# A change to a kernel

A Trainium2 kernel in raw Bass. Each change is traced through the code before it is run; then its result is given, and at the end why.

## The inputs

From the reference program:

~~~python
kernel_name = 'mk_seq_preln_d1_jaxref_r4_0d9228'
~~~

The reference program's inputs, by name, type and shape:

~~~text
L0_attn_x: float32 [2, 2048, 256]
L0_attn_Wq: float32 [256, 256]
L0_attn_bq: float32 [256]
L0_attn_Wk: float32 [256, 256]
L0_attn_bk: float32 [256]
L0_attn_Wv: float32 [256, 256]
L0_attn_bv: float32 [256]
L0_attn_Wo: float32 [256, 256]
L0_attn_bo: float32 [256]
L0_attn_nrope_freq: float32 [1]
L0_ffn_gate_w: float32 [8, 256]
L0_ffn_w_up: float32 [8, 768, 256]
L0_ffn_w_down: float32 [8, 256, 384]
L0_ffn_sg_gate: float32 [384, 256]
L0_ffn_sg_up: float32 [384, 256]
L0_ffn_sg_down: float32 [256, 384]
~~~

## The kernel

This version passes the check below. Parts that the changes do not touch are left out, as marked.

~~~python
import concourse.bass as bass
from concourse import mybir
from contextlib import ExitStack
import numpy as np
def add_ffn_kernel(nc, x, wq, bq, wk, bk, wv, bv, wo, bo, freq, gate_t, experts, out):
    F32, F16, I32, U32 = mybir.dt.float32, mybir.dt.float16, mybir.dt.int32, mybir.dt.uint32
    ALU, ACT, AX = mybir.AluOpType, mybir.ActivationFunctionType, mybir.AxisListType
    ds = bass.ds
    P = 128
    N, D = x.shape
    B, H, HD = 2, 4, 64
    T = N // B
    NT, TB = N // P, T // P
    KD = D // P
    QB = 512
    NQ = T // QB
    NK = T // P
    HP = H // 2
    NBLK = B * NQ * HP
    RH = HD // 4
    EPS = 1e-5
    AHEAD = 1
    ROW = 2 + 2 * D
    WS = 16.0
    XS_ = 32.0
    NE, FF = 9, 384
    UPW = KD * 2 * FF
    DNW = 3 * D
    EARLY = 6
    CH = 2 * FF
    MT = 256
    SHARED_TILES = N // MT
    S1 = 12
    SLOT_TILES = 2 * N // MT + 7
    SDT = (10000.0 - (1.0 - 17 / 100.0) * 10000.0) * 2.0
    MINB = (1.0 - 17 / 100.0) * 10000.0
    ROT = 2.0 * np.pi / (T - 1)
    ctx = ExitStack()
    with ctx:
        def sb(name, shape, dt):
            return ctx.enter_context(nc.sbuf_tensor(name, shape, dt))
        def sem(name):
            return ctx.enter_context(nc.semaphore(name))
# ... lines 44 to 46 left out
        UPC, DNC = NE * UPW * 2, NE * DNW * 2
# ... lines 48 to 50 left out
        xs = xrow[:, :, 2:ROW]
# ... lines 52 to 55 left out
        V = wide[:, UP16 + 4 * QK16:].bitcast(F32).rearrange("p (t d) -> p t d", t=TB)
# ... lines 57 to 61 left out
        pvraw = sb("pvraw", [P, QB], F32)
        recip = sb("recip", [P, QB], F32)
        OT = sb("OT", [P, HP, QB], F32)
        stage = sb("stage", [P, 2, CH], F32)
        wqkv = sb("wqkv", [P, 2, KD, 3 * D], F16)
        wo_sb = sb("wo_sb", [P, KD, D], F32)
# ... lines 68 to 87 left out
        def slot(base, s, n):
            return ring[:, base + s * n:base + (s + 1) * n]
# ... lines 90 to 107 left out
        slots = nc.dram_tensor("slots", (SLOT_TILES * MT, ROW), F16, kind="Internal").ap()
        ytok = nc.dram_tensor("ytok", (2 * N + SLOT_TILES * MT, D), F32, kind="Internal").ap()
        qlo = [accp[:, s, 0:128].bitcast(F16).rearrange("p (h c) -> p h c", h=H) for s in range(2)]
        psum = ctx.enter_context(nc.psum_tensor("psum", [P, 8, 512], F32))
        banks = [psum[:, i, :] for i in range(8)]
        def half(i):
            return banks[i].bitcast(F16)
        def spair(s):
            return psum[:, 2 * s:2 * s + 2, :]
# ... lines 117 to 122 left out
        def upc(m, part):
            return w_up[:, ds(m * (4 * FF) + part * 2 * FF, 2 * FF)]
# ... lines 125 to 129 left out
        qkv_ready = sem("qkv_ready"); qk_ready = sem("qk_ready"); v_ready = sem("v_ready")
        ra_ready = sem("ra_ready"); rope_done = sem("rope_done")
        hi_done = sem("hi_done"); qlo_done = sem("qlo_done"); tr_q = sem("tr_q"); tr_k = sem("tr_k")
        q_stored = sem("q_stored"); k_stored = sem("k_stored")
        a_ready = sem("a_ready"); max_done = sem("max_done"); m8_done = sem("m8_done")
        negm = sem("negm"); mT_ready = sem("mT_ready"); mrow = sem("mrow")
        s_ready = sem("s_ready"); exp_done = sem("exp_done"); pv_done = sem("pv_done")
        pacc = sem("pacc"); dacc = sem("dacc"); accp_free = sem("accp_free")
        den_ready = sem("den_ready"); recip_done = sem("recip_done"); pv_copied = sem("pv_copied")
        ot_ready = sem("ot_ready"); wo_ready = sem("wo_ready"); wo_added = sem("wo_added")
        bo_added = sem("bo_added"); st_in = [sem(f"st_in{s}") for s in range(2)]; wh_done = sem("wh_done"); wl_done = sem("wl_done")
        z_out = sem("z_out"); e_out = sem("e_out"); done = sem("done"); g_in = sem("g_in")
        st2 = sem("st2"); rs2 = sem("rs2"); xn2_ready = sem("xn2_ready"); hi2 = sem("hi2"); lo2 = sem("lo2")
        t2_ready = sem("t2_ready"); xf_ready = sem("xf_ready"); lg_ready = sem("lg_ready"); top_v = sem("top_v")
        top_i = sem("top_i"); lg_kept = sem("lg_kept"); rch = sem("rch"); cnt_in = sem("cnt_in"); cnt = sem("cnt"); ew = sem("ew")
        placed = sem("placed"); routed = sem("routed"); w2_in = [sem(f"w2_in{s}") for s in range(4)]; w2h = sem("w2h"); w2l = sem("w2l")
        scat = [sem(f"scat{h}") for h in range(2)]; xr_in = [sem(f"xr_in{s}") for s in range(2)]; xtT = sem("xtT"); xte = sem("xte")
        g_ready = sem("g_ready"); u_ready = sem("u_ready"); silu = sem("silu"); h_ready = sem("h_ready")
        hh_ready = sem("hh_ready"); hl_ready = sem("hl_ready"); y_ready = sem("y_ready"); y_read = sem("y_read")
        y_out = [sem(f"y_out{s}") for s in range(2)]; gat = [sem(f"gat{g}") for g in range(SHARED_TILES)]; ids_set = sem("ids_set"); ids_kept = sem("ids_kept"); ids_moved = sem("ids_moved")
        weighed = sem("weighed"); comb = [[sem(f"comb_{n}{k}") for k in range(2)] for n in ("pool", "dve")]
        NORM, SPLIT, TURNX, PROJ, SPLITQK, STORE = 5, 4, 3, 2, 1, 0
        def reused(k):
            return not (isinstance(k, int) and k < 2)
        def schedule(e, b, *stages):
            def tick(k):
                for ahead, stage_ in stages:
                    if 0 <= k + ahead < TB:
                        stage_(b, k + ahead, (k + ahead) % 2)
            for k in range(-NORM, 0):
                tick(k)
            with e.Fori(0, (TB - NORM) // 2) as i:
                for j in range(2):
                    for ahead, stage_ in stages:
                        stage_(b, i * 2 + j + ahead, (j + ahead) % 2)
            for k in range((TB - NORM) // 2 * 2, TB):
                tick(k)
        def row_sums(dve, t):
            nc.vector.bn_stats(stats[:, ds(t, 1), :].rearrange("p a n -> p (a n)"),
                               xres[:, ds(t, 1), :].rearrange("p a d -> p (a d)")).then_inc(sums_done, 1)
        def moments(dve, t, c):
            st, mu, va = stats[:, ds(t, TB), :], mean[:, ds(t, TB)], var[:, :]
            dve.wait_ge(sums_done, c * TB + TB)
            nc.vector.tensor_tensor(dm[:, :], st[:, :, 1], st[:, :, 4], ALU.subtract).then_inc(mom, 1)
            nc.vector.tensor_tensor(mu, st[:, :, 1], st[:, :, 4], ALU.add).then_inc(mom, 1)
            nc.vector.tensor_tensor(va, st[:, :, 2], st[:, :, 5], ALU.add).then_inc(mom, 1)
            dve.wait_ge(mom, c * 7 + 3)
            nc.vector.tensor_tensor(dm[:, :], dm[:, :], dm[:, :], ALU.mult).then_inc(mom, 1)
            nc.vector.tensor_scalar(mu, mu, 0.5, None, ALU.mult).then_inc(mom, 1)
            dve.wait_ge(mom, c * 7 + 5)
            nc.vector.scalar_tensor_tensor(out=va, in0=dm[:, :], scalar=D / 4.0, in1=va,
                                           op0=ALU.mult, op1=ALU.add).then_inc(mom, 1)
            dve.wait_ge(mom, c * 7 + 6)
            nc.vector.tensor_scalar(va, va, 1.0 / D, EPS, ALU.mult, ALU.add).then_inc(mom, 1)
        def moments_root(act, c):
            act.wait_ge(mom, c * 7 + 7)
            nc.scalar.activation(var[:, :], var[:, :], ACT.Sqrt).then_inc(root, 1)
        def moments_end(dve, t, c):
            dve.wait_ge(root, c * 3 + 1)
            nc.vector.reciprocal(var[:, :], var[:, :]).then_inc(root, 1)
            dve.wait_ge(root, c * 3 + 2)
            nc.vector.tensor_copy(rstd[:, ds(t, TB)], var[:, :]).then_inc(root, 1)
            dve.wait_ge(root, c * 3 + 3)
        ROWS = [1, 2, 3, 3, 3, 3, 3, 3, 3, 3, 3, 2, 0, 0, 0, 0]
        OUT0, OUT1, TURN = 6, 9, 13
        def rows_of(kt):
            return list(range(sum(ROWS[:kt]), sum(ROWS[:kt + 1])))
        def blocks(e, b, prologue, block, last):
            n = b * (NQ * HP)
            prologue(n, b)
            block(n, b, 0, 0, (0, 1), False, None)
            with e.Fori(0, NQ - 1) as q:
                m = b * (2 * NQ - 2) + q * 2
                block(n + q * 2 + 1, b, q, 1, (q + 1, 0), False, m)
                block(n + q * 2 + 2, b, q + 1, 0, (q + 1, 1), True, m + 1)
            block(n + 2 * NQ - 1, b, NQ - 1, 1, None, False, None)
            last(n, b)
# ... lines 207 to 209 left out
        def _(sp):
            def rows(c):
                sp.dma_start(xres[:, 8 * c:8 * c + 8, :],
                             x[c * 1024:(c + 1) * 1024, :].rearrange("(t p) d -> p t d", p=P)).then_inc(x_in[c // 2], 16)
# ... lines 214 to 216 left out
            rows(2), rows(3)
            sp.dma_start(wo_sb[:, :, :], wo.rearrange("(k p) n -> p k n", p=P)).then_inc(k_in, 16)
            sp.dma_start(gate[:, :, :], gate_t.rearrange("(k p) e -> p k e", p=P)).then_inc(g_in, 16)
            sp.wait_ge(pset, 13)
# ... lines 221 to 237 left out
        def _(pool):
            pool.memset(idf[:, :], 0.0).then_inc(pset, 1)
            pool.memset(idh[:, :], 0.0).then_inc(pset, 1)
            pool.iota(jpos[:, 0:RH], pattern=[[1, RH]], base=0, channel_multiplier=0,
                      allow_small_or_imprecise_dtypes=True).then_inc(pset, 1)
            pool.iota(jpos[:, RH:RH + TB], pattern=[[P, TB]], base=0, channel_multiplier=1,
                      allow_small_or_imprecise_dtypes=True).then_inc(pset, 1)
            pool.wait_ge(pset, 4)
            for m in (idf, idh):
                pool.affine_select(out=m[:, :], in_=m[:, :], compare_op=ALU.not_equal, fill=1.0,
                                   base=0, pattern=[[-1, P]], channel_multiplier=1).then_inc(pset, 1)
            pool.memset(ones[:, :], 1.0).then_inc(pset, 1)
            pool.memset(mt[:, :, :].rearrange("p a c -> p (a c)").bitcast(U32), 0).then_inc(pset, 1)
            pool.wait_ge(pset, 8)
            pool.memset(K2[HD:P, :, :].rearrange("p a c -> p (a c)").bitcast(U32), 0).then_inc(pset, 1)
            pool.memset(Q2[HD:P, :, :].rearrange("p a c -> p (a c)").bitcast(U32), 0).then_inc(pset, 1)
            pool.wait_ge(pset, 10)
            pool.memset(K2[HD:HD + 1, :, :].rearrange("p a c -> p (a c)"), 1.0).then_inc(pset, 1)
            pool.wait_ge(pset, 11)
            pool.memset(zt[:, :].bitcast(U32), 0).then_inc(pset, 1)
            pool.iota(empty_ids, pattern=[[P, SLOT_TILES * MT // P]], base=2 * N, channel_multiplier=1).then_inc(pset, 1)
            pool.memset(tri[:, :], 1.0).then_inc(pset, 1)
# ... lines 260 to 270 left out
            def none(b, k, s):
                pass
            def rope(b, k, s):
                g = b * TB + k
                X = qk[s].rearrange("p (h c j) -> p h c j", h=2 * H, c=4)[:, :, 2:4, :]
                cb = cos[:, ds(k, 1), :].unsqueeze(2).broadcast_to([P, 2 * H, 2, RH])
                sbb = sin[:, ds(k, 1), :].unsqueeze(2).broadcast_to([P, 2 * H, 2, RH])
                pool.wait_ge(qk_ready, g + 1)
                pool.wait_ge(rope_done, (g) * 2 + AHEAD)
                pool.tensor_tensor(ra, X, cb, ALU.mult).then_inc(ra_ready, 1)
                pool.tensor_tensor(rb, X, sbb, ALU.mult).then_inc(ra_ready, 1)
                pool.wait_ge(ra_ready, (g + 1) * 2)
                pool.tensor_tensor(X[:, :, 0, :], ra[:, :, 0, :], rb[:, :, 1, :], ALU.subtract).then_inc(rope_done, 1)
                pool.tensor_tensor(X[:, :, 1, :], ra[:, :, 1, :], rb[:, :, 0, :], ALU.add).then_inc(rope_done, 1)
            def prologue(n, b):
                pool.wait_ge(xn_ready, b * TB + TB)
                bo4 = bo_sb[:, :].unsqueeze(1).broadcast_to([P, 4, D])
                for c in range(4):
                    xs = xres[:, ds(b * TB + 4 * c, 4), :]
                    pool.tensor_tensor(xs, xs, bo4, ALU.add).then_inc(bo_added, 1)
            def block(n, b, q, hp, nxt, add, m):
                pool.wait_ge(accp_free, n + 1)
                for j in range(1, 13):
                    pool.wait_ge(exp_done, n * NK + j + 1)
                    if j == 1:
                        pool.tensor_tensor(accp[:, :, :], Pr[:, 0, :, :], Pr[:, 1, :, :], ALU.add).then_inc(pacc, 1)
                    else:
                        pool.wait_ge(pacc, n * 12 + j - 1 + AHEAD)
                        pool.tensor_tensor(accp[:, :, :], accp[:, :, :], Pr[:, j % 4, :, :], ALU.add).then_inc(pacc, 1)
# ... lines 300 to 310 left out
        def _(act):
# ... lines 312 to 330 left out
            def s1(b, k, s):
                g = b * TB + k
                act.wait_ge(xn_ready, g + 1)
                if reused(k):
                    act.wait_ge(xtp_ready, g - 1)
                nc.scalar.activation(xh[s][:, 0, :], xn[s], ACT.Copy).then_inc(xhi_ready, 1)
            def s1b(b, k, s):
                g = b * TB + k
                act.wait_ge(xtp_ready, g + 1)
                if reused(k):
                    act.wait_ge(qkv_ready, g - 1)
                nc.scalar.activation(xT[s], xtp[s], ACT.Copy).then_inc(xt_ready, 1)
            def s3(b, k, s):
                g = b * TB + k
                act.wait_ge(rope_done, (g + 1) * 2 + AHEAD)
                qv = qk[s][:, 0:D].rearrange("p (h c) -> p h c", h=H)
                kv = qk[s][:, D:2 * D].rearrange("p (h c) -> p h c", h=H)
                nc.scalar.activation(qtok[s].rearrange("p h (a c) -> p h a c", a=2),
                                     qv.unsqueeze(2).broadcast_to([P, H, 2, HD]), ACT.Copy).then_inc(hi_done, 1)
                nc.scalar.activation(ktok[s][:, :, 0:HD], kv, ACT.Copy).then_inc(hi_done, 1)
            def s3b(b, k, s):
                g = b * TB + k
                act.wait_ge(tr_q, g + 1)
                nc.scalar.activation(Q1[:, :, ds(k * P, P)], q1ps, ACT.Copy).then_inc(q_stored, 1)
                nc.scalar.activation(Q2[0:HD, :, ds(k * P, P)], qlps, ACT.Copy).then_inc(q_stored, 1)
            def none(*a):
                pass
            def block(n, b, q, hp, nxt, add, m):
                for kt in range(NK):
                    act.wait_ge(s_ready, n * NK + kt + 1)
                    if kt == 0:
                        act.wait_ge(pacc, n * 12 + AHEAD)
                    elif kt < 3:
                        act.wait_ge(dacc, n * 3 + 1)
                    elif kt == 3:
                        act.wait_ge(dacc, n * 3 + 3)
                    else:
                        act.wait_ge(pacc, n * 12 + max(kt - 4, 1) + AHEAD)
                    nc.scalar.activation(Pr[:, kt % 4, :, :], spair(kt % 2), ACT.Exp, scale=HD ** -0.5).then_inc(exp_done, 1)
                    if kt == 5 and m is not None:
                        act.wait_ge(st_in[1 - hp], b * ((NQ - 1) * 16) + (q + (hp == 1)) * 16)
                        nc.scalar.activation(upc(m, 0), stage[:, 1 - hp, :], ACT.Copy, scale=XS_).then_inc(wh_done, 1)
                act.wait_ge(pv_done, n + 1)
                act.wait_ge(ot_ready, n + AHEAD)
                nc.scalar.activation(pvraw[:, :], pvps, ACT.Copy).then_inc(pv_copied, 1)
            with act.Fori(0, B) as b:
                schedule(act, b, (SPLIT, s1), (TURNX, s1b), (SPLITQK, s3), (STORE, s3b))
                blocks(act, b, none, block, lambda n, b: moments_root(act, b + 1))
        @block_.vector
        def _(dve):
            chain = [0]
            def link(ins, n=1):
                chain[0] += n
                ins.then_inc(dch, 1)
                dve.wait_ge(dch, chain[0])
# ... lines 386 to 399 left out
            PI = 3.1415925
            nc.vector.tensor_scalar(cos[:, :, :], ang, ROT / 2, PI, ALU.mult, ALU.min).then_inc(dch, 1)
            link(nc.vector.tensor_scalar(sin[:, :, :], ang, -ROT, float(np.pi), ALU.mult, ALU.add), 2)
            nc.vector.tensor_scalar(sin[:, :, :], sin[:, :, :], PI, -PI, ALU.min, ALU.max).then_inc(dch, 1)
            moments_end(dve, 0, 0)
            dve.wait_ge(w_high, 1)
# ... lines 406 to 414 left out
            def s1(b, k, s):
                g = b * TB + k
                if reused(k):
                    dve.wait_ge(xlo_ready, g - 1)
                nc.vector.tensor_scalar(xn[s], xres[:, ds(g, 1), :].rearrange("p a d -> p (a d)"),
                                        mean[:, ds(g, 1)], rstd[:, ds(g, 1)], ALU.subtract, ALU.mult).then_inc(xn_ready, 1)
            def s1b(b, k, s):
                g = b * TB + k
                dve.wait_ge(xhi_ready, g + 1)
                nc.vector.tensor_tensor(xh[s][:, 1, :], xn[s], xh[s][:, 0, :], ALU.subtract).then_inc(xlo_ready, 1)
            def s2(b, k, s):
                g = b * TB + k
                dve.wait_ge(qkv_ready, g + 1)
                if reused(k):
                    dve.wait_ge(qlo_done, (g - 1) * 2)
                nc.vector.scalar_tensor_tensor(out=qk[s], in0=banks[2 * s], scalar=1.0 / WS, in1=bias[:, 0:2 * D],
                                               op0=ALU.mult, op1=ALU.add).then_inc(qk_ready, 1)
                nc.vector.scalar_tensor_tensor(out=V[:, ds(k, 1), :].rearrange("p a d -> p (a d)"),
                                               in0=banks[2 * s + 1][:, 0:D], scalar=1.0 / WS,
                                               in1=bias[:, 2 * D:3 * D], op0=ALU.mult, op1=ALU.add).then_inc(v_ready, 1)
            def s3(b, k, s):
                g = b * TB + k
                dve.wait_ge(hi_done, (g + 1) * 2)
                qv = qk[s][:, 0:D].rearrange("p (h c) -> p h c", h=H)
                kv = qk[s][:, D:2 * D].rearrange("p (h c) -> p h c", h=H)
                nc.vector.tensor_tensor(qlo[s][:, :, :], qv, qtok[s][:, :, 0:HD], ALU.subtract).then_inc(qlo_done, 1)
                nc.vector.tensor_tensor(ktok[s][:, :, HD:P], kv, ktok[s][:, :, 0:HD], ALU.subtract).then_inc(qlo_done, 1)
            def s3b(b, k, s):
                g = b * TB + k
                dve.wait_ge(tr_k, g + 1)
                nc.vector.tensor_copy(K1[:, :, ds(k * P, P)], kps).then_inc(k_stored, 1)
                nc.vector.tensor_copy(K2[0:HD, :, ds(k * P, P)], kps[0:HD]).then_inc(k_stored, 1)
            def row_max(n, a):
                dve.wait_ge(a_ready, n * 32 + a + 1)
                nc.vector.tensor_reduce(mx[:, a // 4, a % 4:a % 4 + 1], banks[4 + a % 2][:, :], AX.X, ALU.max).then_inc(max_done, 1)
            def max_col(n):
                dve.wait_ge(max_done, (n + 1) * 32)
                nc.vector.tensor_reduce(m8[:, :], mx[:, :, :], AX.X, ALU.max).then_inc(m8_done, 1)
                dve.wait_ge(m8_done, n + 1)
                nc.vector.tensor_scalar(mt[:, :, HD:HD + 1], m8[:, :].unsqueeze(2), -1.0, None, ALU.mult).then_inc(negm, 1)
            def max_row(n, b, q, hp):
                dve.wait_ge(mT_ready, n + 1)
                nc.vector.tensor_copy(Q2[HD:HD + 1, 2 * hp:2 * hp + 2, ds(q * QB, QB)], mtps[HD:HD + 1]).then_inc(mrow, 1)
            def reciprocals(n, j):
                dve.wait_ge(den_ready, n + AHEAD)
                nc.vector.reciprocal(recip[:, j * P:(j + 1) * P], banks[7][:, j * P:(j + 1) * P]).then_inc(recip_done, 1)
            def normed(n, hp):
                dve.wait_ge(recip_done, n * 4 + AHEAD)
                dve.wait_ge(pv_copied, n + AHEAD)
                nc.vector.tensor_tensor(OT[:, hp, :], pvraw[:, :], recip[:, :], ALU.mult).then_inc(ot_ready, 1)
            def add_out(b, q, r):
                dve.wait_ge(wo_ready, (b * NQ + q) * 2 + r + 1)
                xs = xres[:, ds(b * TB + q * 4 + 2 * r, 2), :]
                nc.vector.tensor_tensor(xs, banks[7][:, :].rearrange("p (a d) -> p a d", a=2), xs, ALU.add).then_inc(wo_added, 1)
            def prologue(n, b):
                for a in range(32):
                    row_max(n, a)
                max_col(n)
                max_row(n, b, 0, 0)
            def block(n, b, q, hp, nxt, add, m):
                for kt in range(NK):
                    if kt < 4 and (hp or add):
                        reciprocals(n, kt)
# ... lines 478 to 487 left out
                    if hp and 8 <= kt < 12:
                        if kt == 8:
                            dve.wait_ge(x_in[1], 32)
                            dve.wait_ge(wo_added, b * (2 * NQ) + AHEAD)
                        row_sums(dve, b * -TB + (q * 4 + (TB + kt - 8)))
                    if hp and not nxt and kt == 12:
# ... lines 494 to 502 left out
                    if kt == 14:
                        dve.wait_ge(exp_done, n * NK + 15)
                        nc.vector.tensor_tensor(accd[:, :, :], Pr[:, 1, :, :], Pr[:, 2, :, :], ALU.add).then_inc(dacc, 1)
                        dve.wait_ge(pacc, n * 12 + 12 + AHEAD)
                        dve.wait_ge(dacc, n * 3 + 4)
                        nc.vector.tensor_tensor(accd[:, :, :], accd[:, :, :], accp[:, :, :], ALU.add).then_inc(dacc, 1)
                        dve.wait_ge(dacc, n * 3 + 5)
                        nc.vector.sem_inc(accp_free, 1)
                dve.wait_ge(exp_done, n * NK + 16)
                nc.vector.tensor_tensor(accd[:, :, :], accd[:, :, :], Pr[:, 3, :, :], ALU.add).then_inc(dacc, 1)
            def last(n, b):
                for j in range(4):
                    reciprocals(n + 8, j)
                normed(n + 8, 1)
                moments_end(dve, b * -TB + TB, b + 1)
                add_out(b, NQ - 1, 0)
                add_out(b, NQ - 1, 1)
            with dve.Fori(0, B) as b:
                schedule(dve, b, (NORM, s1), (SPLIT, s1b), (PROJ, s2), (STORE, s3b), (SPLITQK, s3))
                blocks(dve, b, prologue, block, last)
        @block_.tensor
        def _(pe):
            pe.sem_inc(den_ready, AHEAD)
            pe.wait_ge(pset, 18)
            pe.wait_ge(ln_ready, 1)
            pe.wait_ge(k_in, 16)
            def s1(b, k, s):
                g = b * TB + k
                pe.wait_ge(xlo_ready, g + 1)
                if reused(k):
                    pe.wait_ge(xt_ready, g - 1)
                for a in range(4):
                    m = nc.tensor.transpose(xtp[s][:, a, :], xh[s][:, a // 2, (a % 2) * P:(a % 2 + 1) * P], idh[:, :])
                m.then_inc(xtp_ready, 1)
            def s2(b, k, s):
                g = b * TB + k
                pe.wait_ge(xt_ready, g + 1)
                if reused(k):
                    pe.wait_ge(v_ready, g - 1)
                parts = [(xp, wp, c) for xp, wp in ((0, 0), (0, 1), (1, 0)) for c in range(KD)]
                for o, (bank, lo, hi) in enumerate(((2 * s, 0, 2 * D), (2 * s + 1, 2 * D, 3 * D))):
                    for j, (xp, wp, c) in enumerate(parts):
                        m = nc.tensor.matmul(banks[bank][:, 0:hi - lo], xT[s][:, 2 * xp + c, :], wqkv[:, wp, c, lo:hi],
                                             start=(j == 0), stop=(j == len(parts) - 1))
                m.then_inc(qkv_ready, 1)
            def s3(b, k, s):
                g = b * TB + k
                pe.wait_ge(qlo_done, (g + 1) * 2)
                pe.wait_ge(k_stored, g * 2 + AHEAD)
                for h in range(H):
                    m = nc.tensor.transpose(kps[:, h, :], ktok[s][:, h, :], idh[:, :])
                m.then_inc(tr_k, 1)
                pe.wait_ge(q_stored, g * 2 + AHEAD)
                for h in range(H):
                    nc.tensor.transpose(q1ps[:, h, :], qtok[s][:, h, :], idh[:, :])
                for h in range(H):
                    m = nc.tensor.transpose(qlps[:, h, :], qlo[s][:, h, :], idh[:, :])
                m.then_inc(tr_q, 1)
            def a_mm(n, q, hp, a):
                hh, qt, kc = a // 16, a // 4 % 4, a % 4
                h = 2 * hp + hh
                if a >= 2:
                    pe.wait_ge(max_done, n * 32 + a - 1)
                nc.tensor.matmul(banks[4 + a % 2][:, :], Q1[:, h, ds(q * QB + qt * P, P)], K1[:, h, kc * 512:(kc + 1) * 512],
                                 start=True, stop=True).then_inc(a_ready, 1)
            def m_turn(n):
                pe.wait_ge(negm, n + 1)
                for j in range(8):
                    m = nc.tensor.transpose(mtps[:, j // 4, (j % 4) * P:(j % 4 + 1) * P], mt[:, j, :], idh[:, :])
                m.then_inc(mT_ready, 1)
            def scores(n, q, hp, kt, between=None):
                for hh in range(2):
                    if hh and between:
                        between()
                    h = 2 * hp + hh
                    o = banks[2 * (kt % 2) + hh][:, :]
                    nc.tensor.matmul(o, K1[:, h, kt * P:(kt + 1) * P], Q1[:, h, ds(q * QB, QB)], start=True, stop=False)
                    m = nc.tensor.matmul(o, K2[:, h, kt * P:(kt + 1) * P], Q2[:, h, ds(q * QB, QB)], start=False, stop=True)
                m.then_inc(s_ready, 1)
            def sums(n):
                pe.wait_ge(dacc, n * 3 + 3)
                for hh in range(2):
                    m = nc.tensor.matmul(banks[7][hh * HD:(hh + 1) * HD, :], ones[:, :], accd[:, hh, :], start=True, stop=True)
                m.then_inc(den_ready, 1)
            def out_proj(b, q, r):
                for j in range(2):
                    c = 2 * r + j
                    for hp in range(HP):
                        m = nc.tensor.matmul(banks[7][:, j * D:(j + 1) * D], OT[:, hp, c * P:(c + 1) * P], wo_sb[:, hp, :],
                                             start=(hp == 0), stop=(hp == HP - 1))
                m.then_inc(wo_ready, 1)
            def prologue(n, b):
                pe.wait_ge(q_stored, (b + 1) * (2 * TB) + AHEAD)
                pe.wait_ge(k_stored, (b + 1) * (2 * TB) + AHEAD)
                for a in range(32):
                    a_mm(n, 0, 0, a)
                pe.wait_ge(wo_added, b * (2 * NQ) + AHEAD)
                m_turn(n)
                pe.wait_ge(mrow, n + 1)
                scores(n, 0, 0, 0)
                scores(n, 0, 0, 1)
            def block(n, b, q, hp, nxt, add, m):
                for kt in range(NK):
                    rows = rows_of(kt) if nxt else []
                    def next_row():
                        if rows:
                            a_mm(n + 1, nxt[0], nxt[1], rows.pop(0))
                    if add and kt == OUT0:
                        pe.wait_ge(ot_ready, n + AHEAD)
                        out_proj(b, q - 1, 0)
                    if add and kt == OUT1:
                        pe.wait_ge(wo_added, (b * NQ + q - 1) * 2 + 1 + AHEAD)
                        out_proj(b, q - 1, 1)
                    if nxt and kt == TURN:
                        if add:
                            pe.wait_ge(wo_added, (b * NQ + q) * 2 + AHEAD)
                        elif hp:
                            pe.wait_ge(recip_done, n * 4 + AHEAD)
                        m_turn(n + 1)
                    if kt:
                        next_row()
                    pe.wait_ge(exp_done, n * NK + kt + 1)
                    if kt == 0:
                        pe.wait_ge(pv_copied, n + AHEAD)
                    for hh in range(2):
                        h = 2 * hp + hh
# ... lines 629 to 636 left out
                        scores(n, q, hp, kt + 2, next_row)
                    elif nxt:
                        if kt == NK - 2:
                            pe.wait_ge(mrow, n + 2)
                        scores(n + 1, nxt[0], nxt[1], kt + 2 - NK, next_row)
                    while rows:
                        next_row()
            def last(n, b):
                sums(n + 8)
                pe.wait_ge(ot_ready, n + 8 + AHEAD)
                out_proj(b, NQ - 1, 0)
                pe.wait_ge(wo_added, (b * NQ + NQ - 1) * 2 + 1 + AHEAD)
                out_proj(b, NQ - 1, 1)
            with pe.Fori(0, B) as b:
                schedule(pe, b, (TURNX, s1), (PROJ, s2), (STORE, s3))
                blocks(pe, b, prologue, block, last)
        block_.__exit__(None, None, None)
        NP2 = NT // 2
        FIRST = TB // 3 + 1
        xn2 = [ring[:, (3 + s) * 2 * D:(4 + s) * 2 * D] for s in range(4)]
        xf = [(accp, accd)[s // 2][:, s % 2, :].rearrange("p (k c) -> p k c", k=2 * KD) for s in range(4)]
        st_w = [stage[:, 0, :], stage[:, 1, :], ring[:, 0:CH], ring[:, CH:2 * CH]]
        spare = [stage[:, :, :].rearrange("p a n -> p (a n)"), OT[:, :, :].rearrange("p a n -> p (a n)"),
                 wqkv[:, :, :, :].rearrange("p a k n -> p (a k n)").bitcast(F32)]
        def col(i, n=NT * 8, o=0):
            m, j = (0, i) if i < 6 else (1, i - 6) if i < 10 else (2, i - 10)
            return spare[m][:, j * 256 + o:j * 256 + o + n]
        lg = col(12).rearrange("p (t e) -> p t e", e=8)
        v8 = col(0).rearrange("p (t e) -> p t e", e=8)
        i8 = col(1).bitcast(U32).rearrange("p (t e) -> p t e", e=8)
        i8f = col(2, NT * 2).rearrange("p (t k) -> p t k", k=2)
        oh = [col(3 + k).rearrange("p (t e) -> p t e", e=8) for k in range(2)]
        m16 = col(5, 128).bitcast(F16)
        tot = col(6).rearrange("p (e t) -> p e t", e=8)
        inc = col(7).rearrange("p (e t) -> p e t", e=8)
        cmp = col(8, 128).rearrange("p (e j) -> p e j", e=8)
        nt = col(9, 8)
        endt = col(9, 8, 8)
        start = col(9, 8, 16)
# ... lines 676 to 683 left out
        LATE = 2 * (NE - EARLY)
        def late(i, part):
            return upc(2 * EARLY + i, part)
        def dnc(e, part):
            return w_dn[:, ds(e * (2 * DNW), 2 * DNW)].rearrange("p (k a d) -> p k a d", k=3, a=2)[:, :, part, :]
        def source(d):
            return NE * UPW + d * DNW
        def piece(i):
            if i < LATE:
                return (2 * EARLY + i) * CH, (late(i, 0), late(i, 1)), lambda v: v
            return source(i - LATE), (dnc(i - LATE, 0), dnc(i - LATE, 1)), lambda v: v.rearrange("p (k d) -> p k d", k=3)
        def flow(*stages):
            for k in range(-3, NP2):
                for ahead, stage_ in stages:
                    if 0 <= k + ahead < NP2:
                        stage_(k + ahead, (k + ahead) % 4)
# ... lines 700 to 702 left out
        def _(sp):
            for i in range(LATE + NE):
                if i >= 4:
                    sp.wait_ge(w2l, i - 3)
                o, _, _ = piece(i)
                sp.dma_start(st_w[i % 4], experts[:, o:o + CH]).then_inc(w2_in[i % 4], 16)
        @prep.gpsimd
        def _(pool):
            def low(t, s):
                pool.wait_ge(hi2, t + 1)
                pool.tensor_tensor(xs[:, 2 * t:2 * t + 2, D:2 * D], xn2[s].rearrange("p (t d) -> p t d", t=2),
                                   xs[:, 2 * t:2 * t + 2, 0:D], ALU.subtract).then_inc(lo2, 1)
            flow((1, low))
        @prep.scalar
        def _(act):
            def high(t, s):
                act.wait_ge(xn2_ready, 2 * t + 2)
                nc.scalar.activation(xs[:, 2 * t:2 * t + 2, 0:D], xn2[s].rearrange("p (t d) -> p t d", t=2),
                                     ACT.Copy).then_inc(hi2, 1)
            def columns(t, s):
                act.wait_ge(t2_ready, t + 1)
                if t >= 4:
                    act.wait_ge(lg_ready, t - 3)
                nc.scalar.activation(xf[s], banks[s].rearrange("p (k c) -> p k c", k=2 * KD), ACT.Copy).then_inc(xf_ready, 1)
            def weights(t, s):
                if t < LATE + NE:
                    _, (high_, _), shape = piece(t)
                    act.wait_ge(w2_in[t % 4], (t // 4 + 1) * 16)
                    nc.scalar.activation(high_, shape(st_w[t % 4]), ACT.Copy, scale=XS_).then_inc(w2h, 1)
            def root2(t, s):
                if t == FIRST:
                    moments_root(act, 3)
            flow((2, high), (3, root2), (1, columns), (2, weights))
        @prep.tensor
        def _(pe):
            pe.wait_ge(g_in, 16)
            def turn(t, s):
                pe.wait_ge(xn2_ready, 2 * t + 2)
                if t >= 4:
                    pe.wait_ge(xf_ready, t - 3)
                for c in range(2 * KD):
                    m = nc.tensor.transpose(banks[s][:, c * P:(c + 1) * P], xn2[s][:, c * P:(c + 1) * P], idf[:, :])
                m.then_inc(t2_ready, 1)
            def logits(t, s):
                pe.wait_ge(xf_ready, t + 1)
                for u in range(2):
                    for c in range(KD):
                        m = nc.tensor.matmul(banks[4][:, (2 * t + u) * 8:(2 * t + u + 1) * 8], xf[s][:, u * KD + c, :],
                                             gate[:, c, :], start=(c == 0), stop=(c == KD - 1))
                m.then_inc(lg_ready, 1)
            flow((2, turn), (0, logits))
        @prep.vector
        def _(dve):
            def norm(t, s):
                if t >= 4:
                    dve.wait_ge(t2_ready, t - 3)
                    dve.wait_ge(lo2, t - 3)
                for u in range(2):
                    nc.vector.tensor_scalar(xn2[s][:, u * D:(u + 1) * D], xres[:, 2 * t + u, :], mean[:, 2 * t + u:2 * t + u + 1],
                                            rstd[:, 2 * t + u:2 * t + u + 1], ALU.subtract, ALU.mult).then_inc(xn2_ready, 1)
            def weights(t, s):
                if t < LATE + NE:
                    _, (high_, low_), shape = piece(t)
                    dve.wait_ge(w2h, t + 1)
                    nc.vector.scalar_tensor_tensor(out=low_, in0=shape(st_w[t % 4]), scalar=XS_, in1=high_,
                                                   op0=ALU.mult, op1=ALU.subtract).then_inc(w2l, 1)
            def statistics(t, s):
                for j in range(3 * t, min(3 * t + 3, TB)):
                    row_sums(dve, TB + j)
                if t == FIRST:
                    moments(dve, TB, 3)
                if t == FIRST + 1:
                    moments_end(dve, TB, 3)
            flow((3, norm), (3, statistics), (1, weights))
            dve.wait_ge(lg_ready, NP2)
            nc.vector.tensor_copy(lg, banks[4][:, 0:NT * 8].rearrange("p (t e) -> p t e", e=8)).then_inc(lg_kept, 1)
        prep.__exit__(None, None, None)
        def part(base, s, n):
            return ring[:, base + s * n:base + (s + 1) * n]
        XT = [part(0, s, 512).bitcast(F16).rearrange("p (a c t) -> p a c t", a=2, c=KD) for s in range(2)]
        SG = [part(1024, s, MT) for s in range(2)]
        HF = [part(1536, s, MT) for s in range(2)]
        HH = [part(2048, s, 384).bitcast(F16).rearrange("p (f t) -> p f t", f=3) for s in range(2)]
        HL = [part(2816, s, 384).bitcast(F16).rearrange("p (f t) -> p f t", f=3) for s in range(2)]
        xr = [stage[:, :, :].rearrange("p a n -> p (a n)").bitcast(F16)[:, s * 2 * ROW:(s + 1) * 2 * ROW]
              .rearrange("p (u n) -> p u n", u=2) for s in range(2)]
        ys = [accd[:, s, :].rearrange("p (u d) -> p u d", u=2) for s in range(2)]
        GROW = 8 * D
# ... lines 791 to 795 left out
        ST, RT = SHARED_TILES, SLOT_TILES
        def tiles(e, load, up, down, evac, t0, c0, n, written_out=False):
            def at(i, j):
                return t0 + i, (c0 + j) % 2, c0 + i
            def step(i, j, more=True, before=True):
                up(*at(i, j), (lambda: load(*at(i + 1, j + 1))) if more else None,
                   (lambda: (down(*at(i - 1, j - 1)), evac(*at(i - 1, j - 1)))) if before else None)
# ... lines 803 to 813 left out
        def fs(s, f):
            return (s + f) % 2
        GROUPS = [[g for g in range(ST) if g % 3 == 1 and g < ST - 2], [g for g in range(ST) if g % 3 != 1 or g >= ST - 2]]
        def combine_waits(e, g):
            e.wait_ge(y_read, S1 + RT if g < S1 else g + RT + 1)
            e.wait_ge(gat[g], 16)
        nothing = lambda *a: None
# ... lines 821 to 823 left out
        def _(sp):
            for h in range(2):
                sp.wait_ge(scat[h], 16 * 2 * (NT // 2))
            for j in range(2):
                sp.dma_start(xr[j], slots[j * MT:(j + 1) * MT, :].rearrange("(u p) n -> p u n", p=P)).then_inc(xr_in[j], 16)
            def rows_in(i, j):
                sp.wait_ge(ids_kept, i * 2 + (j + 1))
                sp.dma_start(xr[j], slots[ds((i * 2 + j + 2) * MT, MT), :].rearrange("(u p) n -> p u n", p=P)).then_inc(xr_in[j], 16)
# ... lines 832 to 849 left out
        def _(pool):
            pool.wait_ge(e_out, 16)
            ids_of = wide[:, UPC + DNC:UPC + DNC + NT * ROW].bitcast(U32).rearrange("p (t n) -> p t n", t=NT)[:, :, 0]
            TH = NT // 2
# ... lines 854 to 865 left out
            def keep_ids(t, s, loads):
                pool.wait_ge(xtT, t + (S1 + 1))
                pool.wait_ge(xr_in[s], loads)
                if not (isinstance(t, int) and t < 2):
                    pool.wait_ge(ids_moved, t - 1)
                pool.tensor_tensor(kept[:, s, :].unsqueeze(2), xr[s][:, :, 0:2].bitcast(U32),
                                   zt[:, 0:4].bitcast(U32).unsqueeze(2), ALU.add).then_inc(ids_kept, 1)
            def move_ids(t, s, stores):
                pool.wait_ge(ids_kept, t + 1)
                if not (isinstance(t, int) and t < 1):
                    pool.wait_ge(y_read, t + S1)
                if stores is not None:
                    pool.wait_ge(y_out[s], stores)
                pool.tensor_tensor(ids[:, s, :], kept[:, s, :], zt[:, 0:4].bitcast(U32), ALU.add).then_inc(ids_moved, 1)
            def products_out(s):
                for u in range(2):
                    pool.indirect_dma_start(out=ytok, out_offset=bass.IndirectOffsetOnAxis(ap=ids[:, s, u:u + 1], axis=0),
                                            in_=ys[s][:, u, :], in_offset=None).then_inc(y_out[s], 16)
# ... lines 884 to 907 left out
        def _(act):
            def make(shared):
                def load(t, s, c):
                    act.wait_ge(xtT, c + 1)
                    nc.scalar.activation(XT[s], half(4 + s).rearrange("p (a c t) -> p a c t", a=2, c=KD), ACT.Copy).then_inc(xte, 1)
                def up(t, s, c, mid, late_):
                    for f in range(3):
                        act.wait_ge(g_ready, c * 3 + f + 1)
                        nc.scalar.activation(SG[fs(s, f)], banks[fs(s, f)][:, 0:MT], ACT.Silu, scale=1.0 / XS_).then_inc(silu, 1)
                        act.wait_ge(h_ready, c * 3 + f + 1)
                        nc.scalar.activation(HH[s][:, f, :], HF[fs(s, f)], ACT.Copy).then_inc(hh_ready, 1)
                        if f == 0 and mid:
                            mid()
                        if f == 1 and late_:
                            late_()
                def evac(t, s, c):
                    if shared:
                        return
                    act.wait_ge(y_ready, c + 1)
                    act.wait_ge(ids_moved, t + 1)
                    nc.scalar.activation(ys[s], banks[6 + s].rearrange("p (u d) -> p u d", u=2), ACT.Copy).then_inc(y_read, 1)
                return load, up, nothing, evac
            act.wait_ge(rch, 1)
            nc.scalar.activation(edif, dif, ACT.Exp).then_inc(ew, 1)
            tiles(act, *make(True), 0, 0, S1)
            tiles(act, *make(False), 0, S1, RT)
            tiles(act, *make(True), S1, S1 + RT, ST - S1)
        @moe.vector
        def _(dve):
            chain = [0]
            def link(ins):
                chain[0] += 1
                ins.then_inc(rch, 1)
                dve.wait_ge(rch, chain[0])
            dve.wait_ge(lg_kept, 1)
            for t in range(NT):
                nc.vector.max(v8[:, t, :], lg[:, t, :]).then_inc(top_v, 1)
            dve.wait_ge(top_v, NT)
            for t in range(NT):
                nc.vector.max_index(i8[:, t, :], v8[:, t, :], lg[:, t, :]).then_inc(top_i, 1)
            link(nc.vector.tensor_tensor(dif, v8[:, :, 1], v8[:, :, 0], ALU.subtract))
            dve.wait_ge(top_i, NT)
            link(nc.vector.tensor_copy(i8f, i8[:, :, 0:2]))
            for k in range(2):
                link(nc.vector.tensor_tensor(oh[k], iot[:, 0:8].unsqueeze(1).broadcast_to([P, NT, 8]),
                                             i8f[:, :, k:k + 1].broadcast_to([P, NT, 8]), ALU.is_equal))
            nc.vector.tensor_tensor(m16.rearrange("p (t e) -> p t e", e=8), oh[0], oh[1], ALU.add).then_inc(cnt_in, 1)
            link(nc.vector.memset(one, 1.0))
            dve.wait_ge(cnt, 1)
# ... lines 957 to 984 left out
            def combine(n):
                g = GROUPS[1][n]
                combine_waits(dve, g)
                for k in range(2):
                    for u in range(2):
                        t = 2 * g + u
                        if k:
                            dve.wait_ge(comb[1][0], 2 * n + u + 1)
                        nc.vector.scalar_tensor_tensor(out=xres[:, t, :], in0=gbuf[g][:, u, k, :], scalar=wts[:, k, t:t + 1],
                                                       in1=xres[:, t, :], op0=ALU.mult, op1=ALU.add).then_inc(comb[1][k], 1)
            def beside(k, f):
                return min(max(0, 3 * k + f - 3), len(GROUPS[1]) - 4)
            def make(shared, more=None):
                def up(t, s, c, mid, late_):
                    for f in range(3):
# ... lines 1000 to 1004 left out
                        dve.wait_ge(u_ready, c * 3 + f + 1)
                        nc.vector.tensor_tensor(HF[fs(s, f)], banks[2 + fs(s, f)][:, 0:MT], SG[fs(s, f)], ALU.mult).then_inc(h_ready, 1)
                        dve.wait_ge(hh_ready, c * 3 + f + 1)
                        nc.vector.tensor_tensor(HL[s][:, f, :], HF[fs(s, f)], HH[s][:, f, :], ALU.subtract).then_inc(hl_ready, 1)
                        if f == 1 and late_:
                            late_()
                def evac(t, s, c):
                    if not shared:
                        return
                    if more and c == ST + RT - 1:
                        for n in range(len(GROUPS[1]) - 4, len(GROUPS[1]) - 1):
                            more(n)
                    dve.wait_ge(y_ready, c + 1)
                    x2 = xres[:, ds(t * 2, 2), :].rearrange("p u d -> p (u d)")
                    nc.vector.scalar_tensor_tensor(out=x2, in0=banks[6 + s], scalar=XS_ ** -2, in1=x2,
                                                   op0=ALU.mult, op1=ALU.add).then_inc(y_read, 1)
# ... lines 1021 to 1028 left out
                def expert(t):
                    return NE - 1 if shared else pe.value_load(exid[0:1, ds(t, 1)], min_val=0, max_val=NE - 2)
# ... lines 1031 to 1086 left out
_INS = ["x", "wq", "bq", "wk", "bk", "wv", "bv", "wo", "bo", "freq", "gate_t", "experts"]
def kernel(L0_attn_x, L0_attn_Wq, L0_attn_bq, L0_attn_Wk, L0_attn_bk, L0_attn_Wv, L0_attn_bv, L0_attn_Wo, L0_attn_bo,
# ... lines 1089 to 1094 left out
    D, P = x.shape[-1], 128
# ... lines 1096 to 1105 left out
    for name in _INS:
        a = _np.ascontiguousarray(given[name])
        arrays[f"in_{name}"] = a
        args.append(nc.dram_tensor(f"in_{name}", a.shape, _mybir.dt.from_np(a.dtype), kind="ExternalInput").ap())
    args.append(nc.dram_tensor("out_rows", (x.size // D, D), _mybir.dt.float32, kind="ExternalOutput").ap())
# ... lines 1111 to 1114 left out
~~~

## The check

Each version is built for the chip and then run in the instruction-level simulator with its race detector on. The run must end, and the outputs must be finite and agree with the reference within bounds. A version can fail by a data race, a semaphore race, a deadlock, NaN or inf, wrong values, a read of memory that it has not written, or a refusal by the build. The simulator fills memory that was never written with NaN and refuses most reads of bytes that still belong to an earlier tile.

## Change 1, to the kernel above

~~~diff
--- before.py
+++ after.py
@@ -136,7 +136,7 @@
         s_ready = sem("s_ready"); exp_done = sem("exp_done"); pv_done = sem("pv_done")
         pacc = sem("pacc"); dacc = sem("dacc"); accp_free = sem("accp_free")
         den_ready = sem("den_ready"); recip_done = sem("recip_done"); pv_copied = sem("pv_copied")
-        ot_ready = sem("ot_ready"); wo_ready = sem("wo_ready"); wo_added = sem("wo_added")
+        ot_ready = sem("ot_ready"); quarter = sem("quarter"); wo_ready = sem("wo_ready"); wo_added = sem("wo_added")
         bo_added = sem("bo_added"); st_in = [sem(f"st_in{s}") for s in range(2)]; wh_done = sem("wh_done"); wl_done = sem("wl_done")
         z_out = sem("z_out"); e_out = sem("e_out"); done = sem("done"); g_in = sem("g_in")
         st2 = sem("st2"); rs2 = sem("rs2"); xn2_ready = sem("xn2_ready"); hi2 = sem("hi2"); lo2 = sem("lo2")
@@ -462,10 +462,10 @@
                 dve.wait_ge(recip_done, n * 4 + AHEAD)
                 dve.wait_ge(pv_copied, n + AHEAD)
                 nc.vector.tensor_tensor(OT[:, hp, :], pvraw[:, :], recip[:, :], ALU.mult).then_inc(ot_ready, 1)
-            def add_out(b, q, r):
+            def add_out(b, q, r, bank=banks[7]):
                 dve.wait_ge(wo_ready, (b * NQ + q) * 2 + r + 1)
                 xs = xres[:, ds(b * TB + q * 4 + 2 * r, 2), :]
-                nc.vector.tensor_tensor(xs, banks[7][:, :].rearrange("p (a d) -> p a d", a=2), xs, ALU.add).then_inc(wo_added, 1)
+                nc.vector.tensor_tensor(xs, bank.rearrange("p (a d) -> p a d", a=2), xs, ALU.add).then_inc(wo_added, 1)
             def prologue(n, b):
                 for a in range(32):
                     row_max(n, a)
@@ -511,12 +511,17 @@
                 dve.wait_ge(exp_done, n * NK + 16)
                 nc.vector.tensor_tensor(accd[:, :, :], accd[:, :, :], Pr[:, 3, :, :], ALU.add).then_inc(dacc, 1)
             def last(n, b):
+                dve.wait_ge(pv_copied, n + 8 + AHEAD)
                 for j in range(4):
                     reciprocals(n + 8, j)
-                normed(n + 8, 1)
+                    dve.wait_ge(recip_done, (n + 7) * 4 + (j + 1 + AHEAD))
+                    nc.vector.tensor_tensor(OT[:, 1, j * P:(j + 1) * P], pvraw[:, j * P:(j + 1) * P],
+                                            recip[:, j * P:(j + 1) * P], ALU.mult).then_inc(quarter, 1)
+                dve.wait_ge(quarter, b * 4 + 4)
+                dve.sem_inc(ot_ready, 1)
                 moments_end(dve, b * -TB + TB, b + 1)
-                add_out(b, NQ - 1, 0)
-                add_out(b, NQ - 1, 1)
+                add_out(b, NQ - 1, 0, banks[0])
+                add_out(b, NQ - 1, 1, banks[1])
             with dve.Fori(0, B) as b:
                 schedule(dve, b, (NORM, s1), (SPLIT, s1b), (PROJ, s2), (STORE, s3b), (SPLITQK, s3))
                 blocks(dve, b, prologue, block, last)
@@ -584,11 +589,13 @@
                 for hh in range(2):
                     m = nc.tensor.matmul(banks[7][hh * HD:(hh + 1) * HD, :], ones[:, :], accd[:, hh, :], start=True, stop=True)
                 m.then_inc(den_ready, 1)
-            def out_proj(b, q, r):
+            def out_proj(b, q, r, bank=banks[7], by_quarters=False):
                 for j in range(2):
                     c = 2 * r + j
+                    if by_quarters:
+                        pe.wait_ge(quarter, b * 4 + (c + 1))
                     for hp in range(HP):
-                        m = nc.tensor.matmul(banks[7][:, j * D:(j + 1) * D], OT[:, hp, c * P:(c + 1) * P], wo_sb[:, hp, :],
+                        m = nc.tensor.matmul(bank[:, j * D:(j + 1) * D], OT[:, hp, c * P:(c + 1) * P], wo_sb[:, hp, :],
                                              start=(hp == 0), stop=(hp == HP - 1))
                 m.then_inc(wo_ready, 1)
             def prologue(n, b):
@@ -643,10 +650,8 @@
                         next_row()
             def last(n, b):
                 sums(n + 8)
-                pe.wait_ge(ot_ready, n + 8 + AHEAD)
-                out_proj(b, NQ - 1, 0)
-                pe.wait_ge(wo_added, (b * NQ + NQ - 1) * 2 + 1 + AHEAD)
-                out_proj(b, NQ - 1, 1)
+                for r in range(2):
+                    out_proj(b, NQ - 1, r, banks[r], True)
             with pe.Fori(0, B) as b:
                 schedule(pe, b, (TURNX, s1), (PROJ, s2), (STORE, s3))
                 blocks(pe, b, prologue, block, last)
@@ -662,8 +667,8 @@
             m, j = (0, i) if i < 6 else (1, i - 6) if i < 10 else (2, i - 10)
             return spare[m][:, j * 256 + o:j * 256 + o + n]
         lg = col(12).rearrange("p (t e) -> p t e", e=8)
-        v8 = col(0).rearrange("p (t e) -> p t e", e=8)
-        i8 = col(1).bitcast(U32).rearrange("p (t e) -> p t e", e=8)
+        v8 = col(6).rearrange("p (t e) -> p t e", e=8)
+        i8 = col(7).bitcast(U32).rearrange("p (t e) -> p t e", e=8)
         i8f = col(2, NT * 2).rearrange("p (t k) -> p t k", k=2)
         oh = [col(3 + k).rearrange("p (t e) -> p t e", e=8) for k in range(2)]
         m16 = col(5, 128).bitcast(F16)
@@ -745,9 +750,11 @@
                 m.then_inc(t2_ready, 1)
             def logits(t, s):
                 pe.wait_ge(xf_ready, t + 1)
+                if t >= 8:
+                    pe.wait_ge(lg_kept, t // 2 - 3)
                 for u in range(2):
                     for c in range(KD):
-                        m = nc.tensor.matmul(banks[4][:, (2 * t + u) * 8:(2 * t + u + 1) * 8], xf[s][:, u * KD + c, :],
+                        m = nc.tensor.matmul(banks[4 + t // 2 % 4][:, (2 * (t % 2) + u) * 8:(2 * (t % 2) + u + 1) * 8], xf[s][:, u * KD + c, :],
                                              gate[:, c, :], start=(c == 0), stop=(c == KD - 1))
                 m.then_inc(lg_ready, 1)
             flow((2, turn), (0, logits))
@@ -773,9 +780,25 @@
                     moments(dve, TB, 3)
                 if t == FIRST + 1:
                     moments_end(dve, TB, 3)
-            flow((3, norm), (3, statistics), (1, weights))
-            dve.wait_ge(lg_ready, NP2)
-            nc.vector.tensor_copy(lg, banks[4][:, 0:NT * 8].rearrange("p (t e) -> p t e", e=8)).then_inc(lg_kept, 1)
+            def keep(g):
+                dve.wait_ge(lg_ready, 2 * g + 2)
+                nc.vector.tensor_copy(lg[:, 4 * g:4 * g + 4, :], banks[4 + g % 4][:, 0:32]
+                                      .rearrange("p (t e) -> p t e", e=8)).then_inc(lg_kept, 1)
+            def best(g):
+                dve.wait_ge(lg_kept, g + 1)
+                for t in range(4 * g, 4 * g + 4):
+                    nc.vector.max(v8[:, t, :], lg[:, t, :]).then_inc(top_v, 1)
+                dve.wait_ge(top_v, 4 * g + 4)
+                for t in range(4 * g, 4 * g + 4):
+                    nc.vector.max_index(i8[:, t, :], v8[:, t, :], lg[:, t, :]).then_inc(top_i, 1)
+            def choice(t, s):
+                if t and t % 2 == 0:
+                    keep(t // 2 - 1)
+                if t > NP2 // 2:
+                    best(t - NP2 // 2 - 1)
+            flow((3, norm), (3, statistics), (1, weights), (0, choice))
+            keep(NP2 // 2 - 1)
+            best(NP2 // 2 - 1)
         prep.__exit__(None, None, None)
         def part(base, s, n):
             return ring[:, base + s * n:base + (s + 1) * n]
@@ -939,12 +962,6 @@
                 chain[0] += 1
                 ins.then_inc(rch, 1)
                 dve.wait_ge(rch, chain[0])
-            dve.wait_ge(lg_kept, 1)
-            for t in range(NT):
-                nc.vector.max(v8[:, t, :], lg[:, t, :]).then_inc(top_v, 1)
-            dve.wait_ge(top_v, NT)
-            for t in range(NT):
-                nc.vector.max_index(i8[:, t, :], v8[:, t, :], lg[:, t, :]).then_inc(top_i, 1)
             link(nc.vector.tensor_tensor(dif, v8[:, :, 1], v8[:, :, 0], ALU.subtract))
             dve.wait_ge(top_i, NT)
             link(nc.vector.tensor_copy(i8f, i8[:, :, 0:2]))
~~~

### Trace

1. The diff, in order.
 - New semaphore `quarter`.
 - `add_out` takes `bank`, default `banks[7]`.
 - DVE `last`: `pv_copied` wait first; per-quarter reciprocal and multiply into `OT[:, 1, ...]`; `sem_inc(ot_ready, 1)`; `add_out` from banks 0 and 1.
 - PE `out_proj` takes `bank` and `by_quarters`; `last` drops its waits on `ot_ready` and `wo_added`.
 - `v8`, `i8` move from `col(0)`, `col(1)` (stage) to `col(6)`, `col(7)` (OT).
 - `logits` rotates banks 4 to 7 and waits `lg_kept`.
 - DVE prep gains `keep`, `best`, `choice`; the moe top-2 block goes.

2. Sizes. `ROWS` sums to 32, `last` uses `n + 8`, and `wo_added` rises by `2 * NQ` a batch. These fit T=2048, NQ=4, HP=2, TB=16, NT=32, NP2=16, D=256.

3. `recip_done` in `last`. `normed(n)` waited for `n * 4 + AHEAD` after four increments a block, so the count carries a start of 1 (set in unprinted lines). For b=0, `reciprocals(1..7)` bring it to 29. The new wait at j=0 is 7*4+2=30, met exactly by the first reciprocal of `reciprocals(8, 0)`; j=3 wants 33, the fourth. For b=1, n=8: 61 before, 62 wanted at j=0. Exact each time.

4. `pv_copied` moved earlier: can it close a cycle? The value n+9 is the one `normed(n + 8)` used. ACT's last copy waits `ot_ready` n+8, given by `normed(n + 7, 0)` inside the last block, and `pv_done` from PE. DVE has already issued the last `accd` addition, so PE's `sums` can go on. No cycle.

5. `quarter` runs 1..4 for b=0 and 5..8 for b=1. PE waits `b * 4 + (c + 1)`: c = 0,1 for r=0 and 2,3 for r=1, so 1,2,3,4, then 5..8. Only DVE increments it, with a `recip_done` wait between increments. PE reads `OT[:, 1, c*P:...]`, which is quarter c.

6. Does dropping PE's `ot_ready` wait leave `OT[:, 0, ...]` unordered? That half is written by `normed(n + 7, 0)`. ACT waits `ot_ready` n+8 before its last `pvraw` copy, DVE waits that copy's `pv_copied`, and only then writes quarters. PE's `quarter` wait therefore follows the hp=0 write through real waits. Overwriting `OT[:, 1, ...]` follows the q=2 projection, since DVE's `add_out` for it waited `wo_ready`.

7. `ot_ready` total. `sem_inc` is a sequencer action, and the Trainium skill (PSUM buffer page) warns that such an increment does not wait for earlier engine work. Here `dve.wait_ge(quarter, b * 4 + 4)` precedes it, and each quarter's increment rides on its multiply. The count gains one per batch, as `normed` gave. ACT in block 8 waits 9 = 1+8 before overwriting `pvraw`, after all quarters read it.

8. Banks 0 and 1 in `last`. Earlier users are the scores of kt=14, read by ACT; PE waited `exp_done` up to kt=15 in the block, so both are free. Bank 7 keeps the denominators, and quarter reads of bank 7 coincide with PE writes to bank 0 or 1, which are different banks. `add_out` reads bank 0 after `wo_ready` 7 (b=0) and bank 1 after 8, so the removed `wo_added` wait guarded only the shared bank.

9. Next batch: PE `s2` with k=0 writes banks 0 and 1, and `reused(0)` is False, so no `v_ready` wait. Is the read by `add_out` finished? `s2` waits `xt_ready` 17, from ACT after `xtp_ready` 17, from PE after `xlo_ready` 17, from DVE `s1b`, which waits ACT's `xhi_ready`, which follows DVE `s1`. Both DVE instructions come after `add_out` in the queue. The Trainium skill (PSUM and tensor-engine pages) makes the VectorE queue strict FIFO. The kernel also leans on this in `s2`: PE waits only `v_ready`, though bank `2 * s` is read by the `qk_ready` instruction before it. Two DVE instructions and two round trips lie between the read and the write, so the order holds, though indirectly.

10. Bank 7 in batch 1: all reads by `reciprocals` were waited for by DVE through `recip_done` before its later signals. `prologue` still waits `wo_added` 9. After batch 1, prep's `turn` writes banks 0 and 1 only after `xn2_ready` from later DVE work.

11. `logits` indices. t=0,1 fill bank 4 columns 0..31; t=8,9 return to bank 4 after `lg_kept` 1, which is `keep(0)`. t=14,15 use bank 7 after `lg_kept` 4, which is `keep(3)`. `keep(g)` waits `lg_ready` 2g+2, so both tiles are written before it reads columns 0:32; its target rows 4g..4g+3 equal 2t+u. Each start clears written bits, not data, so finished neighbours in the bank survive.

12. Can `choice` block the pipeline? At k=2 DVE waits `lg_ready` 2, from logits 1 at PE's k=1. That needs ACT's columns 1 at k=0 and `xn2_ready` from norms already issued. PE at k=8 needs `keep(0)`, issued by DVE at k=2; at k=14 it needs `keep(3)`, issued at k=8. ACT's `root2` at k=3 needs moments issued before `choice(3)`. Weights on ACT at k need `w2l` from DVE's trip k-3. No wait points back.

13. `best`: t=9 gives group 0, t=15 gives 6, and the tail does `keep(7)`, `best(7)`. `keep(6)` ran at t=14, so `lg_kept` 7 is met. `top_v` waits go 4, 8, ..., 32. In moe, `dif` reads `v8` after `top_v` 32 was waited for on this engine, and the `top_i` wait of 32 remains before `i8f`. All 32 tiles are covered.

14. Aliases. In prep the stage is still DMA landing space (`st_w[0]`, `st_w[1]`), so the old columns would collide; OT is idle after the last projection, and `lg_ready` from PE orders its reads. `col(6)` and `col(7)` are also `tot` and `inc`. `dif` and `i8f` read `v8` and `i8` and are linked by `rch` before `cnt`-dependent work that would produce `tot`. `lg` at `col(12)` lies in `wqkv`, whose last PE reads precede. Unprinted lines 676–683 and 957–984 are not judged.

15. Forecast. Every counter matches and every reused bank has an ordered release. The riskiest access is the batch-1 write of banks 0 and 1 without `v_ready`, closed by `pe.wait_ge(xt_ready, g + 1)` tracing back to DVE work queued after `add_out`. A pass is expected, with a small share for a data race there or in left-out lines.

Verdict before the run: it passes the check (chance of passing: 83 in 100).

### Result

The version passed the check.

## Why change 1 passed

A near version failed with a data race:

~~~text
PsumBankConflict: PSUM bank conflict (core 0): PE WRITE(psum) and the earlier DVE READ(psum) both use PSUM bank 7, partitions 0-31, and nothing orders them: the earlier instruction is DVE instruction #539 and engine PE is only synchronized with DVE instructions through #538.
Prior Instruction I-2907 : DVE Reciprocal wait:S[den_ready]>=R[DVE_tmp_2897] out=[dt.float32@recip_set+128:[[512, 128], [1, 128]]] in=[dt.float32@psum_set+3712:[[4096, 128], [1, 128]]]  update:S[recip_done]++1
[cut]
~~~

From that version to this one (the hunks that bear on the fault; 2 others are left out):

~~~diff
--- before.py
+++ after.py
@@ -463,8 +463,8 @@
                 dve.wait_ge(pv_copied, n + AHEAD)
                 nc.vector.tensor_tensor(OT[:, hp, :], pvraw[:, :], recip[:, :], ALU.mult).then_inc(ot_ready, 1)
-            def add_out(b, q, r):
+            def add_out(b, q, r, bank=banks[7]):
                 dve.wait_ge(wo_ready, (b * NQ + q) * 2 + r + 1)
                 xs = xres[:, ds(b * TB + q * 4 + 2 * r, 2), :]
-                nc.vector.tensor_tensor(xs, banks[7][:, :].rearrange("p (a d) -> p a d", a=2), xs, ALU.add).then_inc(wo_added, 1)
+                nc.vector.tensor_tensor(xs, bank.rearrange("p (a d) -> p a d", a=2), xs, ALU.add).then_inc(wo_added, 1)
             def prologue(n, b):
                 for a in range(32):
@@ -521,6 +521,6 @@
                 dve.sem_inc(ot_ready, 1)
                 moments_end(dve, b * -TB + TB, b + 1)
-                add_out(b, NQ - 1, 0)
-                add_out(b, NQ - 1, 1)
+                add_out(b, NQ - 1, 0, banks[0])
+                add_out(b, NQ - 1, 1, banks[1])
             with dve.Fori(0, B) as b:
                 schedule(dve, b, (NORM, s1), (SPLIT, s1b), (PROJ, s2), (STORE, s3b), (SPLITQK, s3))
@@ -590,5 +590,5 @@
                     m = nc.tensor.matmul(banks[7][hh * HD:(hh + 1) * HD, :], ones[:, :], accd[:, hh, :], start=True, stop=True)
                 m.then_inc(den_ready, 1)
-            def out_proj(b, q, r, by_quarters=False):
+            def out_proj(b, q, r, bank=banks[7], by_quarters=False):
                 for j in range(2):
                     c = 2 * r + j
@@ -596,5 +596,5 @@
                         pe.wait_ge(quarter, b * 4 + (c + 1))
                     for hp in range(HP):
-                        m = nc.tensor.matmul(banks[7][:, j * D:(j + 1) * D], OT[:, hp, c * P:(c + 1) * P], wo_sb[:, hp, :],
+                        m = nc.tensor.matmul(bank[:, j * D:(j + 1) * D], OT[:, hp, c * P:(c + 1) * P], wo_sb[:, hp, :],
                                              start=(hp == 0), stop=(hp == HP - 1))
                 m.then_inc(wo_ready, 1)
@@ -651,7 +651,6 @@
             def last(n, b):
                 sums(n + 8)
-                out_proj(b, NQ - 1, 0, True)
-                pe.wait_ge(wo_added, (b * NQ + NQ - 1) * 2 + 1 + AHEAD)
-                out_proj(b, NQ - 1, 1, True)
+                for r in range(2):
+                    out_proj(b, NQ - 1, r, banks[r], True)
             with pe.Fori(0, B) as b:
                 schedule(pe, b, (TURNX, s1), (PROJ, s2), (STORE, s3))
~~~

The fragile place is `last`. PE starts `out_proj` as soon as the first `quarter` increment arrives, while DVE still has three reciprocals to read from bank 7. The line that keeps this right is `out_proj(b, NQ - 1, r, banks[r], True)`, with `add_out(b, NQ - 1, 0, banks[0])` and its `banks[1]` twin: bank 7 then holds only the denominators while banks 0 and 1 take the projection.

The near version had the same per-quarter wait but wrote `banks[7][:, j * D:(j + 1) * D]`. Its message names a DVE Reciprocal reading at 3712 = 7*512+128, the j=1 quarter. PE was synchronized only through #538, likely the j=0 multiply that raises `quarter`, and the pending read was #539. The kernel before the change was protected by `pe.wait_ge(ot_ready, n + 8 + AHEAD)`, behind all four reciprocals.

The message names the shared bank and the missing order; the Trainium skill's PSUM page gives the rule that two engines in one bank and quadrant need ordering, even at disjoint columns. Here the columns overlap as well: the c=0 projection writes columns 0 to 255, and the pending j=1 read covers 128 to 255. Banks 0 and 1 are free because PE has waited `exp_done` through kt=15. DVE's reads of them precede batch 1's `s1b`, whose `xlo_ready` leads through `xt_ready` to PE's `s2`. The near version on a chip: not run; that page gives a collision error and mostly wrong data for a read that meets the write in time.

The trace in hindsight. The forecast was right. Step 8 decided it: quarter reads of bank 7 "coincide with PE writes to bank 0 or 1, which are different banks", exactly the separation the near version lacked. The final step nonetheless named the batch-1 reuse of banks 0 and 1 as riskiest; step 9's chain closes that, and the clean run agrees in the simulator. Recounted: `recip_done` 29 then 30 to 33, and 61 then 62; `quarter` 1 to 8; `lg_kept` 1 at t=8 and 4 at t=14. Steps 3, 4 and 7 rest on starting counts of 1 in left-out lines, and step 14 left lines 676–683 and 957–984 unjudged; the pass shows no fault there under the check.

To carry over. When a whole-result wait is split into per-piece waits so a consumer starts early, check whether its PSUM output shares a bank with pieces the producer has still to read; disjoint columns do not help.
